# A change to a kernel

A Trainium2 kernel in raw Bass for eight cores. Each change is traced through the code before it is run; then its result is given, and at the end why.

## The inputs

From the reference program:

~~~python
kernel_name = 'mk_audio_tower_d1_tok_audfeat1024_r4_edd173'
~~~

The reference program's inputs, by name, type and shape, before any split over the cores:

~~~text
x: float32 [128, 250, 256]
L0_tok_w: float32 [256, 256]
L0_attn_time_maa_x: float32 [256]
L0_attn_time_maa_wkvrg: float32 [5, 256]
L0_attn_tm_w1: float32 [256, 160]
L0_attn_tm_w2: float32 [5, 32, 256]
L0_attn_time_decay: float32 [256]
L0_attn_td_w1: float32 [256, 64]
L0_attn_td_w2: float32 [64, 256]
L0_attn_time_faaaa: float32 [16, 16]
L0_attn_Wr: float32 [256, 256]
L0_attn_Wk: float32 [256, 256]
L0_attn_Wv: float32 [256, 256]
L0_attn_Wg: float32 [256, 256]
L0_attn_Wo: float32 [256, 256]
L0_attn_ln_w: float32 [256]
L0_attn_ln_b: float32 [256]
L0_ffn_combine_weights: float32 [2048, 8]
L0_ffn_top_idx: int32 [512, 8]
L0_ffn_W1: float32 [8, 256, 1024]
L0_ffn_b1: float32 [8, 1024]
L0_ffn_W2: float32 [8, 1024, 256]
L0_ffn_b2: float32 [8, 256]
~~~

## The kernel

This version passes the check below. Parts that the changes do not touch are left out, as marked.

~~~python
from contextlib import ExitStack
import concourse.bass as bass
from concourse import mybir
F32 = mybir.dt.float32
I32 = mybir.dt.int32
BF16 = mybir.dt.bfloat16
ALU = mybir.AluOpType
ACT = mybir.ActivationFunctionType
AX_X = mybir.AxisListType.X
P = 128
C = 256
NC = C // P
T = 125
B = 128
NCORES = 8
BL = B // NCORES
EPS = 1e-5
SIZES = (4, 4, 4, 4)
NG = len(SIZES)
assert sum(SIZES) == BL
STARTS = tuple(sum(SIZES[:g]) * T for g in range(NG))
GB = max(SIZES)
GT = GB * T
K = 16
HEADS = P // K
LORA = 32
NMIX = 5
DW = 64
UNITS = NC * K
BATCH = 4
BATCHES = UNITS // BATCH
QUAD = 32
VREP_RING, KV_RING, RING, RS_RING = 4, 3, 4, 10
PADS, MADE = 3, 6
E, CAP, FF, NTOK = 8, 512, 1024, 2048
NF = FF // P
TPE = CAP // P
NQ = E * NF
HID_RING, H_BANKS = 4, 2
EARLY = 5
MOE = "moe"
MSEQ = -(-NTOK // T)
MFULL = MSEQ // NCORES
MT = MFULL * T + NTOK - (MSEQ - 1) * T
MTILES = -(-MT // P)
PLACES = 104
PASSES = -(-MT // PLACES)
assert PLACES <= P
assert MSEQ == NCORES * MFULL + 1 and MT <= STARTS[NG - 2]
COL = {"maa_x": 0, "maa": NC, "decay": NC * 6, "u": NC * 7, "ln_w": NC * 8, "ln_b": NC * 9}
NPAR = NC * 10
AHEAD_SLOT = {"tok0": 17, "tok1": 18, "mean": 21, "var": 25}
AHEAD_STEP = {"diff": 10, "gate": 20, "cent": 23, "xn": 28, "sx": 28, "xxx": 30}
SOONER = {1: 8}
FRONT_SLOT = {"m": 0, "m4": 1, "td": 6, "ww0": 8, "ww1": 8, "k0": 10, "k1": 11, "v0": 13, "v1": 14, "r0": 15, "r1": 16,
              "g0": 22, "g1": 23,
              **{f"delta{f}{c}": (3, 5, 7, 9, 12)[f] for f in range(NMIX) for c in range(NC)}}
RUK_SLOT = {"ruk0": 24, "ruk1": 26}
SCAN_SLOT = {"var0": 27}
TAIL_SLOT = {"var1": 9, "out0": 18, "out1": 20}
TAKE_0, TAKE_1 = 23, 7
YLAG = 5
FRONT_BANKS, TAIL_BANKS = 5, 1
NORM_WALK, FIRST_STEP_WALK, STEP_LAG = NG, NG + 1, -2
NORM_SLOT = {"mean": 2, "var": 7, "turn0": 14, "turn1": 15, "turn2": 16}
GATHER_AT, TAKE_STEP, SCATTER_AT, LISTS_STEP = 1, 2, 4, 1
MATCH_STEP = 5
LAYER_LAG = 2
STEPS, STEP_SLOTS = 1, 1
def walks():
    def at(g):
        return g if 0 <= g < NG else None
    return [(at(s + 1), at(s), at(s - 1), at(s - 2)) for s in range(-1, NG + 3)]
def steps_of(n, u):
    at = (n - FIRST_STEP_WALK) * UNITS + u - STEP_LAG
    return [q for q in range(at * STEPS // STEP_SLOTS, (at + 1) * STEPS // STEP_SLOTS) if 0 <= q < NQ]
def ahead_at(step, g):
    return (AHEAD_SLOT | AHEAD_STEP)[step] - SOONER.get(g, 0)
def pe_uses(kind):
    uses = []
    for n, (ahead, front, scan, tail) in enumerate(walks()):
# ... lines 82 to 101 left out
FRONT_TURN = {(use, g): n for n, (_, _, use, g) in enumerate(pe_uses("front"))}
TAIL_TURN = {(use, g): n for n, (_, _, use, g) in enumerate(pe_uses("tail"))}
def value_of(u):
    return u % BATCH * (K // BATCH) + u % K // BATCH
def lora_rows(f):
    first = f * LORA if f < NMIX - 1 else (f - 1) * LORA
    return slice(first, first + LORA)
def wait(eng, sem, value):
    if value > 0:
        eng.wait_ge(sem, value)
def tower(nc, d):
    with ExitStack() as ctx:
        def sb(name, shape, dt=F32):
            return ctx.enter_context(nc.sbuf_tensor(name, shape, dt))
        def ps(name):
            return ctx.enter_context(nc.psum_tensor(name, [P, 512], F32))
        def sem(name):
            return ctx.enter_context(nc.semaphore(name))
# ... lines 120 to 123 left out
        td_w2 = sb("td_w2", [P, C])
        head_u = sb("head_u", [P, NC, P])
        head_mean = sb("head_mean", [P, P])
        head_to_value = sb("head_to_value", [P, P])
        value_sum = sb("value_sum", [P, K // BATCH, QUAD])
# ... lines 129 to 133 left out
        def ahead_part(first, chunks):
            return ahead_buf[:, first * GT:(first + chunks) * GT].rearrange("p (c n) -> p c n", n=GT)
# ... lines 136 to 146 left out
        x_f = sb("x_f", [P, NMIX, NC, GT])
        rk = m_buf[:, 0:NC * GT].rearrange("p (c n) -> p c n", n=GT)
        w_s = sb("w_s", [P, 2, NC, GB, T])
        k_s = sb("k_s", [P, 2, NC, GT])
        r_s = sb("r_s", [P, 2, NC, GB, T])
        v_f = sb("v_f", [P, 2, NC, GT])
        gate = sb("gate", [P, 2, NC, GT])
        y_now = sb("y_now", [P, 2, NC, GT])
        vrep = sb("vrep", [P, VREP_RING, GT])
        kv = sb("kv", [P, KV_RING, GT])
        state = sb("state", [P, RING, GT + 1])
        rs = sb("rs", [P, RS_RING, GT])
        y = sb("y", [P, 2, NC, GT])
        y_sq = sb("y_sq", [P, NC, GT])
        params = sb("params", [P, NPAR])
        ident = sb("ident", [P, P])
        slots = sb("slots", [P, P])
        slot_col = sb("slot_col", [P, 1])
# ... lines 165 to 169 left out
        row_of = sb("row_of", [P, E, E], BF16)
        pos8 = sb("pos8", [E, MT])
        scale8 = sb("scale8", [E, MT])
        pos_t = sb("pos_t", [P, MTILES, E])
        most8 = sb("most8", [E, 1])
        most = sb("most", [1, 1])
# ... lines 176 to 178 left out
        same = flat_f[:, 0:E * TPE * MT // 2].bitcast(BF16).rearrange("p (t n) -> p t n", n=MT)
# ... lines 180 to 190 left out
        o_rows = m_buf[:, 2 * C:4 * C].rearrange("p (s n) -> p s n", s=2)
        pick = sx[:].rearrange("p c n -> p (c n)")[:, 0:2 * MTILES * PLACES] \
            .rearrange("p (s j n) -> p s j n", s=2, j=MTILES)
        spread = xn[:].rearrange("p c b t -> p (c b t)")[:, 0:2 * MT].rearrange("p (s n) -> p s n", s=2)
        front_bank = [ps(f"front{n}") for n in range(FRONT_BANKS)]
        tail_bank = [ps(f"tail{n}") for n in range(TAIL_BANKS)]
        y_ps = [ps(f"y_ps{n}") for n in range(NC)]
        h_banks, o_bank, sum_banks = front_bank[0:H_BANKS], front_bank[2], front_bank[3:5]
        params_ready = sem("params_ready")
        lists_ready = sem("lists_ready")
        biases_ready = sem("biases_ready")
        picks_made = sem("picks_made")
        same_ready = sem("same_ready")
# ... lines 204 to 206 left out
        turned = sem("turned")
        turned_read = sem("turned_read")
# ... lines 209 to 247 left out
        xf_ready = sem("xf_ready")
        xw_ready = sem("xw_ready")
        decay_ready = sem("decay_ready")
        r_copied = sem("r_copied")
        vrep_loaded = [sem(f"vrep_loaded{n}") for n in range(VREP_RING)]
        kv_ready = sem("kv_ready")
        scanned = sem("scanned")
        rs_ready = sem("rs_ready")
        y_part = sem("y_part")
        y_read = sem("y_read")
        y_squared = sem("y_squared")
        yrstd_ready = sem("yrstd_ready")
        yn_ready = sem("yn_ready")
# ... lines 261 to 265 left out
        def place(use, g):
            if (use, g) in FRONT_TURN:
                turn, n = divmod(FRONT_TURN[use, g], FRONT_BANKS)
                return front_bank[n], turn, front_filled[n], front_read[n]
            turn, n = divmod(TAIL_TURN[use, g], TAIL_BANKS)
            return tail_bank[n], turn, tail_filled[n], tail_read[n]
        def bank_of(use, g):
            return place(use, g)[0]
        def read_sem(use, g):
            return place(use, g)[3]
        def free(eng, use, g):
            _, turn, _, read = place(use, g)
            wait(eng, read, turn)
        def filled(eng, use, g):
            _, turn, fill, _ = place(use, g)
            wait(eng, fill, turn + 1)
        def was_read(eng, use, g):
            _, turn, _, read = place(use, g)
            wait(eng, read, turn + 1)
        def cols(g):
            return MT if g == MOE else SIZES[g] * T
        def by_seq(ap):
            return ap.rearrange("p (b t) -> p b t", t=T)
        def moe_cols(g):
            return min(max(MT - STARTS[g], 0), cols(g))
        def stores(count):
            return sum(moe_cols(g) < cols(g) for g in range(max(count, 0)))
        w1_dram = d["W1"].rearrange("e (c p) f -> e p c f", p=P)
        w2_dram = d["W2"].rearrange("e (n p) c -> e p n c", p=P)
        def rows_of(j):
            return min(P, MT - j * P)
        def load_w1(eng, e):
            eng.dma_start(w1[:, e % 2], w1_dram[e % E]).then_inc(w_loaded[e % 2], 16)
        def load_w2(eng, e):
            eng.dma_start(w2[:, e % 2], w2_dram[e % E]).then_inc(w_loaded[e % 2], 16)
        def load_lists(eng, e):
            for wide, source in ((scale_wide, scale8), (pos_wide, pos8)):
                eng.dma_start(wide[:, e % 2, :],
                              source[e % E:e % E + 1, :].unsqueeze(1).to_broadcast([1, P, MT])) \
                    .then_inc(lists_wide[e % 2], 16)
        def if_overflow(engine):
            engine.wait_ge(flag_ready, 1)
            return engine.If(engine.value_load(overflow[0:1, 0:1], min_val=0, max_val=1) > 0)
        block = ctx.enter_context(nc.Block())
        def each_slot(eng_slot):
            for n, stages in enumerate(walks()):
                for u in range(UNITS):
                    eng_slot(n, u, *stages)
        def load_x(eng, g):
            eng.dma_start(x_in[:, :, 0:cols(g)], x_dram[:, :, STARTS[g]:STARTS[g] + cols(g)]).then_inc(x_loaded, 16)
        def load_square(eng, tile, name, done):
            eng.dma_start(tile[:], d[name].rearrange("(c p) n -> p c n", p=P)).then_inc(done, 16)
        SMALL = 1 + NMIX + 2 + 4
        def make_diff(engine, g):
            engine.tensor_tensor(diff[:, :, 0:cols(g)], x_in[:, 0:NC, 0:cols(g)], x_in[:, NC:2 * NC, 0:cols(g)],
                                 ALU.subtract).then_inc(diff_ready, 1)
        def make_sx(engine, g):
            for c in range(NC):
                last = engine.tensor_tensor(by_seq(sx[:, c, 0:cols(g)]), xn[:, c, 0:SIZES[g], 0:T],
                                            xn[:, c, 0:SIZES[g], 1:T + 1], ALU.subtract)
            last.then_inc(sx_ready, 1)
        @block.sync
        def _(sp):
# ... lines 329 to 331 left out
            sp.dma_start(own_w, d["own_w"]).then_inc(lists_ready, 16)
            sp.dma_start(ident[:], d["ident"]).then_inc(lists_ready, 16)
            load_square(sp, tm_w1, "tm_w1", small_ready)
            sp.wait_ge(zeroed, PADS)
            for f in range(NMIX):
                sp.dma_start(tm_w2[lora_rows(f), f, :], d["tm_w2"][f * LORA:(f + 1) * LORA, :]).then_inc(small_ready, 16)
            sp.dma_start(td_w1[:, :, 0:DW], d["td_w1"].rearrange("(c p) n -> p c n", p=P)).then_inc(small_ready, 16)
            sp.dma_start(td_w2[0:DW, :], d["td_w2"]).then_inc(small_ready, 16)
            load_square(sp, w_k, "Wk", big_ready)
            load_square(sp, w_r, "Wr", big_ready)
            sp.dma_start(slots[:], d["slots"]).then_inc(biases_ready, 16)
            sp.dma_start(slot_col[:], d["slot_col"]).then_inc(biases_ready, 16)
            sp.dma_start(b1[:], d["b1"].rearrange("p (e n) -> p e n", e=E)).then_inc(biases_ready, 16)
            sp.dma_start(b2[:], d["b2"]).then_inc(biases_ready, 16)
            def spread_values(u, g):
                c, v = u // K, value_of(u)
                if u == 0:
                    was_read(sp, "v0", g)
                    was_read(sp, "v1", g)
                wait(sp, kv_ready, g * UNITS + u - VREP_RING + 1)
                rows = v_f[v * HEADS:(v + 1) * HEADS, g % 2, c, 0:cols(g)]
                sp.dma_start(vrep[:, u % VREP_RING, 0:cols(g)], rows.unsqueeze(1).to_broadcast([HEADS, K, cols(g)])) \
                    .then_inc(vrep_loaded[u % VREP_RING], 16)
            def slot(n, u, ahead, front, scan, tail):
                if scan is not None:
                    spread_values(u, scan)
                if n == NORM_WALK and u == 8:
                    sp.wait_ge(xn_ready, NG)
                    sp.wait_ge(res_ready, NG)
                    filled(sp, "m4", NG - 1)
                    for e in range(2):
                        load_w2(sp, e)
                if n == NORM_WALK:
                    for e, use in enumerate(("r1", "g1")):
                        if u == FRONT_SLOT[use] + 3:
                            filled(sp, use, NG - 1)
                            load_w1(sp, e)
                if n == NORM_WALK and u == FRONT_SLOT["g1"] + 4:
                    sp.wait_ge(pos_ready, 1)
                    sp.wait_ge(moe_xn_ready, 1)
                    for e in range(2):
                        load_lists(sp, e)
                for q in steps_of(n, u):
                    e, step = divmod(q, NF)
                    if step == LISTS_STEP and 1 <= e < E - 1:
                        sp.wait_ge(spread_made, e)
                        load_lists(sp, e + 1)
            each_slot(slot)
            sp.wait_ge(moe_summed, NC)
            sp.dma_start(out_dram[:, :, 0:MT], h_moe[:]).then_inc(moe_stored, 16)
            sp.wait_ge(moe_stored, 16)
        @block.tensor
        def _(pe):
            pe.wait_ge(made, MADE)
            pe.wait_ge(tok_ready, 16)
            def dense(use, g, weights, moving):
                bank, _, fill, _ = place(use, g)
                free(pe, use, g)
                for i in range(NC):
                    last = nc.tensor.matmul(bank[:, 0:cols(g)], weights(i), moving(i)[:, 0:cols(g)],
                                            start=(i == 0), stop=(i == NC - 1))
                last.then_inc(fill, 1)
            def single(use, g, weights, moving):
                bank, _, fill, _ = place(use, g)
                free(pe, use, g)
                nc.tensor.matmul(bank[:, 0:cols(g)], weights, moving[:, 0:cols(g)], start=True, stop=True) \
                    .then_inc(fill, 1)
            def choose_rows():
                pe.wait_ge(picks_made, E + 1)
                for t in range(E * TPE):
                    if t % TPE == 0:
                        pe.wait_ge(same_ready, t // TPE + 1)
                    last = nc.tensor.matmul(y_ps[0][0:E, 0:MT], row_of[:, t // TPE, :], same[:, t, :],
                                            start=(t == 0), stop=(t == E * TPE - 1))
                last.then_inc(counted, 1)
            def turn_places():
                pe.wait_ge(pos_ready, 1)
                for j in range(MTILES):
                    rows = slice(j * P, j * P + rows_of(j))
                    nc.tensor.transpose(y_ps[1][0:rows_of(j), j * E:(j + 1) * E], pos8[:, rows], ident[0:E, 0:E])
                at = MTILES * E
                nc.tensor.transpose(y_ps[1][0:1, at:at + E], most8[:], ident[0:E, 0:E]).then_inc(turned, 1)
            def norm_use(use, g):
                bank, _, fill, _ = place(use, g)
                if use == "mean":
                    for group in range(NG):
                        if moe_cols(group):
                            was_read(pe, "out0", group)
                            was_read(pe, "out1", group)
                    dense(use, g, lambda i: mean_w[:], lambda i: h_moe[:, i, :])
                elif use == "var":
                    pe.wait_ge(moe_squared, 1)
                    dense(use, g, lambda i: mean_w[:], lambda i: moe_sq[:, i, :])
                else:
                    j = int(use[-1])
                    pe.wait_ge(moe_xn_ready, 1)
                    free(pe, use, g)
                    for i in range(NC):
                        last = nc.tensor.transpose(bank[0:rows_of(j), i * P:(i + 1) * P],
                                                   moe_xn[:, i, j * P:j * P + rows_of(j)], ident[:])
                    last.then_inc(fill, 1)
            def gather(e):
                pe.wait_ge(pick_ready, e + 1)
                if e == 0:
                    for j in range(MTILES):
                        was_read(pe, f"turn{j}", MOE)
                bank, _, fill, _ = place(f"gather{e}", MOE)
                free(pe, f"gather{e}", MOE)
                for i in range(NC):
                    for j in range(MTILES):
                        last = nc.tensor.matmul(bank[:, i * PLACES:(i + 1) * PLACES], x_rows[:, j, i * P:(i + 1) * P],
                                                pick[:, e % 2, j, :], start=(j == 0), stop=(j == MTILES - 1))
                last.then_inc(fill, 1)
            def first_layer(q):
                e, n = divmod(q, NF)
                if n == 0:
                    pe.wait_ge(w_loaded[e % 2], 32 * (e // 2 + 1))
                    was_read(pe, f"gather{e}", MOE)
                wait(pe, hid_ready, q - H_BANKS + 1)
                for i in range(NC):
                    last = nc.tensor.matmul(h_banks[q % H_BANKS][:, 0:PLACES], w1[:, e % 2, i, n * P:(n + 1) * P],
                                            x_got[:, e % 2, i * PLACES:(i + 1) * PLACES],
                                            start=(i == 0), stop=(i == NC - 1))
                last.then_inc(h_filled, 1)
            def second_layer(q):
                e, n = divmod(q, NF)
                pe.wait_ge(hid_ready, q + 1)
                if n == 0:
                    wait(pe, o_ready, e)
                nc.tensor.matmul(o_bank[0:PLACES, 0:C], hid[:, q % HID_RING, :], w2[:, e % 2, n, :],
                                 start=(n == 0), stop=(n == NF - 1)).then_inc(hid_used, 1)
            def scatter(e):
                if e == 0:
                    pe.wait_ge(biases_ready, 16 * 4)
                    for c in range(NC):
                        nc.tensor.matmul(sum_banks[c][:, 0:MT], b2[:, c * P:(c + 1) * P], scale8[:], start=True,
                                         stop=False, skip_group_check=True)
                pe.wait_ge(o_ready, e + 1)
                pe.wait_ge(spread_made, e + 1)
                for c in range(NC):
                    last = nc.tensor.matmul(sum_banks[c][:, 0:MT], o_rows[:, e % 2, c * P:(c + 1) * P],
                                            spread[:, e % 2, :], start=False, stop=True, skip_group_check=True)
                last.then_inc(scattered, 1)
            def expert_step(q):
                e, n = divmod(q, NF)
                if q == 0:
                    gather(0)
                first_layer(q)
                if n == GATHER_AT and e + 1 < E:
                    gather(e + 1)
                if q >= LAYER_LAG:
                    second_layer(q - LAYER_LAG)
                if n == SCATTER_AT and e > 0:
                    scatter(e - 1)
                if q == NQ - 1:
                    for late in range(NQ - LAYER_LAG, NQ):
                        second_layer(late)
                    scatter(e)
# ... lines 490 to 525 left out
            def tail_use(use, g):
                c = int(use[-1])
                if use in ("ruk0", "ruk1"):
                    was_read(pe, f"r{c}", g)
                    single(use, g, head_u[:, c, :], rk[:, c, :])
                elif use in ("var0", "var1"):
                    wait(pe, y_squared, g * NC + c + 1)
                    single(use, g, head_mean[:], y_sq[:, c, :])
                else:
                    wait(pe, z_ready, g * NC + NC)
                    dense(use, g, lambda i: w_o[:, i, c * P:(c + 1) * P], lambda i: y[:, g % 2, i, :])
            def sum_keys(b, g):
                c, j = divmod(b, K // BATCH)
                wait(pe, rs_ready, g * UNITS + (b + 1) * BATCH)
                if j == 0:
                    wait(pe, y_read, g * NC + c - 1)
                for q in range(BATCH):
                    u = b * BATCH + q
                    last = nc.tensor.matmul(y_ps[c][q * QUAD:(q + 1) * QUAD, 0:cols(g)], value_sum[:, j, :],
                                            rs[:, (g * UNITS + u) % RS_RING, 0:cols(g)], start=(j == 0),
                                            stop=(j == K // BATCH - 1))
                last.then_inc(y_part, 1)
            uses = [(n, slot, use, g, kind, f) for kind, f in (("front", front_use), ("tail", tail_use))
                    for n, slot, use, g in pe_uses(kind)]
            def slot(n, u, ahead, front, scan, tail):
                if n == 0 and u == AHEAD_SLOT["var"] + 1:
                    choose_rows()
                if n == 1 and u == FRONT_SLOT["m4"] + 1:
                    turn_places()
                b, off = divmod(u - YLAG, BATCH)
                if off == BATCH - 1:
                    if b >= 0 and scan is not None:
                        sum_keys(b, scan)
                    if b < 0 and tail is not None:
                        sum_keys(BATCHES + b, tail)
                for walk, at, use, g, kind, emit in uses:
                    if (walk, at) == (n, u):
                        if g != MOE:
                            emit(use, g)
                        elif kind == "front":
                            norm_use(use, g)
                for q in steps_of(n, u):
                    expert_step(q)
# ... lines 569 to 579 left out
        def _(dve):
            nc.vector.memset(tm_w2[:], 0.0).then_inc(zeroed, 1)
            nc.vector.memset(td_w1[:], 0.0).then_inc(zeroed, 1)
            nc.vector.memset(td_w2[:], 0.0).then_inc(zeroed, 1)
            nc.vector.memset(mean_w[:], 1.0 / C).then_inc(made, 1)
            nc.vector.memset(eps4[:], 4 * EPS).then_inc(made, 1)
# ... lines 586 to 590 left out
            def set_up():
# ... lines 592 to 597 left out
                by_head = w_v[:].rearrange("p i (o v h) -> p (i o) h v", o=NC, h=HEADS)
                nc.vector.tensor_reduce(w_v_sum[:], by_head, AX_X, ALU.add).then_inc(w_v_summed, 1)
                dve.wait_ge(w_v_summed, 1)
                for n in range(NC * NC):
# ... lines 602 to 605 left out
            def compare_lists(first, last_expert):
                if first == 0:
                    dve.wait_ge(lists_ready, 16 * 4)
                    nc.vector.tensor_copy(idx_f[:], idx[:]).then_inc(count_step, 1)
                    dve.wait_ge(count_step, 1)
                for t in range(first * TPE, last_expert * TPE):
                    last = nc.vector.tensor_scalar(same[:, t, :], ids, idx_f[:, t:t + 1], None, ALU.is_equal)
                    if t % TPE == TPE - 1:
                        last.then_inc(same_ready, 1)
            def place_rows():
                dve.wait_ge(counted, 1)
                count = y_ps[0][0:E, 0:MT]
                nc.vector.memset(ones8, 1.0).then_inc(count_step, 1)
                nc.vector.tensor_tensor(scale8[:], count, own_w, ALU.mult).then_inc(count_step, 1)
                nc.vector.tensor_scalar(present, count, 1.0, None, ALU.min).then_inc(count_step, 1)
                dve.wait_ge(count_step, 4)
                nc.vector.tensor_tensor_scan(places, ones8, present, 0.0, ALU.mult, ALU.add).then_inc(count_step, 1)
                dve.wait_ge(count_step, 5)
                nc.vector.tensor_tensor(places, places, present, ALU.mult).then_inc(count_step, 1)
                dve.wait_ge(count_step, 6)
                nc.vector.tensor_reduce(most8[:], places, AX_X, ALU.max)
                nc.vector.tensor_scalar(pos8[:], places, -1.0, None, ALU.add).then_inc(pos_ready, 1)
            def take_places():
                nc.vector.memset(pos_t[:], -1.0).then_inc(turned_read, 1)
                dve.wait_ge(turned, 1)
                dve.wait_ge(turned_read, 1)
                for j in range(MTILES):
                    rows = rows_of(j)
                    nc.vector.tensor_copy(pos_t[0:rows, j, :], y_ps[1][0:rows, j * E:(j + 1) * E])
                at = MTILES * E
                nc.vector.tensor_reduce(most[:], y_ps[1][0:1, at:at + E], AX_X, ALU.max).then_inc(turned_read, 1)
                dve.wait_ge(turned_read, 2)
                nc.vector.tensor_scalar(overflow[:], most[:], float(PLACES), None, ALU.is_gt).then_inc(flag_ready, 1)
            def make_pick(e):
                if e >= 2:
                    filled(dve, f"gather{e - 2}", MOE)
                for j in range(MTILES):
                    last = nc.vector.tensor_scalar(pick[:, e % 2, j, :], slots[:, 0:PLACES],
                                                   pos_t[:, j, e % E:e % E + 1], None,
                                                   ALU.is_equal)
                last.then_inc(pick_ready, 1)
            def make_spread(e):
                dve.wait_ge(lists_wide[e % 2], 32 * (e // 2 + 1))
                wait(dve, scattered, e - 1)
                nc.vector.scalar_tensor_tensor(spread[:, e % 2, :], pos_wide[:, e % 2, :], slot_col[:],
                                               scale_wide[:, e % 2, :], ALU.is_equal, ALU.mult) \
                    .then_inc(spread_made, 1)
            def expert_step(q):
                e, n = divmod(q, NF)
                if n == MATCH_STEP:
                    make_spread(e)
                    if e + 2 < E:
                        make_pick(e + 2)
            def multiply(u, g):
                c = u // K
                if u == 0:
                    was_read(dve, "k0", g)
                    was_read(dve, "k1", g)
                count = g * UNITS + u
                wait(dve, vrep_loaded[u % VREP_RING], 16 * (count // VREP_RING + 1))
                wait(dve, scanned, count - KV_RING + 1)
                nc.vector.tensor_tensor(kv[:, (g * UNITS + u) % KV_RING, 0:cols(g)], vrep[:, u % VREP_RING, 0:cols(g)],
                                        k_s[:, g % 2, c, 0:cols(g)], ALU.mult).then_inc(kv_ready, 1)
            def scan_unit(u, g):
                if u == 0:
                    wait(dve, decay_ready, g * NC + NC)
                wait(dve, kv_ready, g * UNITS + u + 1)
                wait(dve, rs_ready, g * UNITS + u + 1 - RING)
                w = w_s[:, g % 2, u // K, 0:SIZES[g]].rearrange("p b t -> p (b t)")
                nc.vector.tensor_tensor_scan(state[:, u % RING, 1:cols(g) + 1], w,
                                             kv[:, (g * UNITS + u) % KV_RING, 0:cols(g)],
                                             0.0, ALU.mult, ALU.add).then_inc(scanned, 1)
            def take_y(c, g):
                wait(dve, y_part, g * BATCHES + (c + 1) * (K // BATCH))
                if g > 1:
                    filled(dve, "out1", g - 2)
                nc.vector.tensor_tensor(y[:, g % 2, c, 0:cols(g)], y_ps[c][:, 0:cols(g)], y_now[:, g % 2, c, 0:cols(g)],
                                        ALU.add).then_inc(y_read, 1)
            def normalise(c, g):
                wait(dve, yrstd_ready, g * NC + c + 1)
                nc.vector.tensor_tensor(y[:, g % 2, c, 0:cols(g)], y[:, g % 2, c, 0:cols(g)], y_sq[:, c, 0:cols(g)],
                                        ALU.mult).then_inc(yn_ready, 1)
            def slot(n, u, ahead, front, scan, tail):
# ... lines 689 to 714 left out
                if n == FIRST_STEP_WALK and u == 0:
                    filled(dve, "ruk1", NG - 1)
                    nc.vector.memset(o_rows[P - QUAD:, :, :], 0.0).then_inc(outputs_padded, 1)
                for q in steps_of(n, u):
                    expert_step(q)
                if scan is not None:
                    multiply(u, scan)
                    if u >= 1:
                        scan_unit(u - 1, scan)
                if u == 0 and tail is not None:
                    scan_unit(UNITS - 1, tail)
                if scan is not None:
                    if u == TAKE_0:
                        take_y(0, scan)
                    if u == SCAN_SLOT["var0"] + 3:
                        normalise(0, scan)
                if tail is not None:
                    g = tail
                    if u == TAKE_1:
                        take_y(1, g)
# ... lines 735 to 757 left out
                if front is not None:
# ... lines 759 to 778 left out
                    for c in range(NC):
# ... lines 780 to 786 left out
                        if u == RUK_SLOT[f"ruk{c}"] + 1:
# ... lines 788 to 790 left out
                            nc.vector.tensor_tensor(y_now[:, g % 2, c, 0:cols(g)], bank_of(use, g)[:, 0:cols(g)],
                                                    v_f[:, g % 2, c, 0:cols(g)], ALU.mult).then_inc(read_sem(use, g), 1)
                if ahead is not None:
                    g = ahead
# ... lines 795 to 845 left out
        def _(pool):
            nc.gpsimd.memset(row_of[:], 0.0).then_inc(picks_made, 1)
            nc.gpsimd.memset(x_rows[:], 0.0).then_inc(rows_zeroed, 1)
            pool.wait_ge(picks_made, 1)
            for e in range(E):
                nc.gpsimd.memset(row_of[:, e, e:e + 1], 1.0).then_inc(picks_made, 1)
            pool.wait_ge(made, MADE)
            def read_state(u, g):
                wait(pool, scanned, g * UNITS + u + 1)
                if u == 0:
                    wait(pool, r_copied, g * NC + NC)
                wait(pool, y_part, (g * UNITS + u - RS_RING) // BATCH + 1)
                r = r_s[:, g % 2, u // K, 0:SIZES[g]].rearrange("p b t -> p (b t)")
                nc.gpsimd.tensor_tensor(rs[:, (g * UNITS + u) % RS_RING, 0:cols(g)], r,
                                        state[:, u % RING, 0:cols(g)], ALU.mult) \
                    .then_inc(rs_ready, 1)
            def slot(n, u, ahead, front, scan, tail):
                if scan is not None and u >= 2:
                    read_state(u - 2, scan)
                if u < 2 and tail is not None:
                    read_state(UNITS - 2 + u, tail)
                if ahead is not None:
                    g = ahead
                    if u == ahead_at("diff", g) and g > 0:
                        wait(pool, x_loaded, 16 * (g + 1))
                        wait(pool, h_ready, g)
                        make_diff(nc.gpsimd, g)
                    if u == ahead_at("sx", g) and g > 0:
                        wait(pool, xn_ready, g + 1)
                        make_sx(nc.gpsimd, g)
                if front is not None:
                    g = front
                    for f in range(1, NMIX):
                        if u == FRONT_SLOT[f"delta{f}0"] + 2:
                            was_read(pool, f"delta{f}0", g)
                            was_read(pool, f"delta{f}1", g)
                            for c in range(NC):
                                last = nc.gpsimd.tensor_tensor(by_seq(x_f[:, f, c, 0:cols(g)]),
                                                               by_seq(x_f[:, f, c, 0:cols(g)]),
                                                               xn[:, c, 0:SIZES[g], 1:T + 1], ALU.add)
                            last.then_inc(xf_ready, 1)
            each_slot(slot)
        @block.scalar
        def _(act):
            def tanh_tables():
                nc.scalar.preload_act_table_set("silu_and_others")
# ... lines 892 to 895 left out
            act.dma_start(head_mean[:], d["head_block"]).then_inc(small_ready, 16)
            act.dma_start(head_to_value[:], d["head_to_value"]).then_inc(small_ready, 16)
            act.dma_start(value_sum[:], d["value_sum"].rearrange("p (j m) -> p j m", m=QUAD)).then_inc(small_ready, 16)
            load_square(act, w_g, "Wg", big_ready)
            load_square(act, w_o, "Wo", big_ready)
            def exp_tables():
                nc.scalar.preload_act_table_set("natural_log_exp_and_others")
            act.wait_ge(made, MADE)
            def column(name, c):
                return params[:, COL[name] + c:COL[name] + c + 1]
            def inverse_root(out, use, g, eps, done, tables=False):
                if tables:
                    exp_tables()
                filled(act, use, g)
                nc.scalar.activation(out, bank_of(use, g)[:, 0:cols(g)], ACT.Ln, bias=eps[:]).then_inc(read_sem(use, g), 1)
                was_read(act, use, g)
                nc.scalar.activation(out, out, ACT.Exp, scale=-0.5).then_inc(done, 1)
            def square(c, g):
                wait(act, y_read, g * NC + c + 1)
                wait(act, yn_ready, (g - 1) * NC + c + 1)
                nc.scalar.activation(y_sq[:, c, 0:cols(g)], y[:, g % 2, c, 0:cols(g)], ACT.Square).then_inc(y_squared, 1)
            def take_rows(e):
                use = f"gather{e}"
                filled(act, use, MOE)
                if e >= 2:
                    act.wait_ge(h_filled, (e - 1) * NF)
                nc.scalar.copy(x_got[:, e % 2, :], bank_of(use, MOE)[:, 0:NC * PLACES]).then_inc(read_sem(use, MOE), 1)
            def take_outputs(e):
                act.wait_ge(hid_used, (e + 1) * NF)
                act.wait_ge(outputs_padded, 1)
                wait(act, scattered, e - 1)
                nc.scalar.copy(o_rows[0:PLACES, e % 2, :], o_bank[0:PLACES, 0:C]).then_inc(o_ready, 1)
            def gelu(q):
                e, n = divmod(q, NF)
                act.wait_ge(h_filled, q + 1)
                wait(act, hid_used, q - HID_RING + 1)
                nc.scalar.activation(hid[:, q % HID_RING, :], h_banks[q % H_BANKS][:, 0:PLACES], ACT.Gelu_apprx_tanh,
                                     bias=b1[:, e % E, n:n + 1]).then_inc(hid_ready, 1)
            def expert_step(q):
                e, n = divmod(q, NF)
                if q == 0:
                    act.wait_ge(biases_ready, 16 * 4)
                    take_rows(0)
                if n == TAKE_STEP and e > 0:
                    take_outputs(e - 1)
                gelu(q)
                if n == GATHER_AT + 1 and e + 1 < E:
                    take_rows(e + 1)
                if n == 0 and 0 < e < E - 1:
                    load_w1(act, e + 1)
                if n == TAKE_STEP and 0 < e < E - 1:
                    load_w2(act, e + 1)
                if q == NQ - 1:
                    take_outputs(e)
            def slot(n, u, ahead, front, scan, tail):
# ... lines 951 to 977 left out
                if tail is not None:
# ... lines 979 to 984 left out
                    for c in range(NC):
                        if u == (0, TAIL_SLOT["var1"] + 4)[c]:
                            wait(act, yn_ready, g * NC + c + 1)
                            nc.scalar.activation(y[:, g % 2, c, 0:cols(g)], y[:, g % 2, c, 0:cols(g)], ACT.Identity,
                                                 bias=column("ln_b", c), scale=column("ln_w", c)).then_inc(affine_ready, 1)
                    if u == TAIL_SLOT["out1"] + 3 and moe_cols(g) < cols(g):
                        was_read(act, "out0", g)
# ... lines 992 to 997 left out
                if front is not None:
# ... lines 999 to 1004 left out
                    if u == FRONT_SLOT["ww0"] + 1:
                        wait(act, scanned, (g - 1) * UNITS)
                        for c in range(NC):
                            use = f"ww{c}"
# ... lines 1009 to 1016 left out
                    for c in range(NC):
                        use = f"k{c}"
                        if u == FRONT_SLOT[use] + 1:
                            wait(act, kv_ready, (g - 1) * UNITS)
                            filled(act, use, g)
                            nc.scalar.copy(k_s[:, g % 2, c, 0:cols(g)], bank_of(use, g)[:, 0:cols(g)]) \
                                .then_inc(read_sem(use, g), 1)
                        use = f"v{c}"
                        if u == FRONT_SLOT[use] + 1:
                            filled(act, use, g)
                            nc.scalar.copy(v_f[:, g % 2, c, 0:cols(g)], bank_of(use, g)[:, 0:cols(g)]) \
                                .then_inc(read_sem(use, g), 1)
                        use = f"r{c}"
                        if u == FRONT_SLOT[use] + 1:
                            wait(act, rs_ready, (g - 1) * UNITS)
                            filled(act, use, g)
                            nc.scalar.copy(r_s[:, g % 2, c, 0:SIZES[g], 1:T],
                                           by_seq(bank_of(use, g)[:, 0:cols(g)])[:, :, 1:T]).then_inc(r_copied, 1)
                        use = f"g{c}"
# ... lines 1036 to 1074 left out
def core_sequences():
    rest = list(range(MSEQ, B))
    cores = []
    for j in range(NCORES):
        own = list(range(j * MFULL, (j + 1) * MFULL)) + ([MSEQ - 1] if j == 0 else [])
        cores.append(own + [rest.pop(0) for _ in range(BL - len(own))])
    return cores
def kernel(**inputs):
    import numpy as np
    import concourse.bacc as bacc
    from concourse.bass_utils import run_bass_kernel_spmd
    def get(name):
        return np.asarray(inputs[name])
    def columns(a):
        return a.reshape(-1, P).T
    attn = "L0_attn_"
    idx = get("L0_ffn_top_idx")
    if idx.dtype.itemsize == 8:
        idx = np.ascontiguousarray(idx).view(np.int32).reshape(CAP, E, 2)[:, :, 0]
    own = np.arange(P)
    by_value = np.arange(C).reshape(NC, HEADS, K).transpose(0, 2, 1).reshape(-1)
    shared = {
        "tok_w": get("L0_tok_w"), "Wr": get(attn + "Wr"), "Wk": get(attn + "Wk"), "Wv": get(attn + "Wv")[:, by_value],
        "Wg": get(attn + "Wg")[:, by_value], "Wo": get(attn + "Wo")[by_value], "tm_w1": get(attn + "tm_w1"),
        "tm_w2": get(attn + "tm_w2").reshape(NMIX * LORA, C), "td_w1": get(attn + "td_w1"),
        "td_w2": get(attn + "td_w2"),
        "params": np.concatenate([columns(get(attn + n)) for n in
                                  ("time_maa_x", "time_maa_wkvrg", "time_decay", "time_faaaa")]
                                 + [columns(get(attn + n)[by_value]) for n in ("ln_w", "ln_b")], 1),
        "head_block": (own[:, None] % HEADS == own % HEADS).astype(np.float32),
        "head_to_value": (own[:, None] // K == own % HEADS).astype(np.float32),
        "value_sum": (np.arange(QUAD) == np.arange(K // BATCH)[:, None] * HEADS + (own // K)[:, None, None])
        .astype(np.float32).reshape(P, -1),
        "idx": idx.reshape(TPE, P, E).transpose(1, 2, 0).reshape(P, E * TPE),
        "ident": np.eye(P, dtype=np.float32),
        "slots": np.ascontiguousarray(np.broadcast_to(own.astype(np.float32), (P, P))),
        "slot_col": own.astype(np.float32)[:, None],
        "b1": get("L0_ffn_b1").reshape(E, NF, P).transpose(2, 0, 1).reshape(P, E * NF),
        "b2": get("L0_ffn_b2"),
        "W1": get("L0_ffn_W1"), "W2": get("L0_ffn_W2"),
    }
    shared = {"in_" + name: np.ascontiguousarray(a) for name, a in shared.items()}
# ... lines 1117 to 1119 left out
    for seqs in cores:
# ... lines 1121 to 1124 left out
        in_maps.append({
            **shared,
            "in_x": np.ascontiguousarray(x[seqs].reshape(BL * T, 2, C).transpose(1, 2, 0)),
            "in_own_w": own_w,
            "in_ids": np.ascontiguousarray(np.broadcast_to(np.where(mine, tokens, -1).astype(np.float32), (P, MT))),
        })
    nc = bacc.Bacc("TRN2", target_bir_lowering=False, num_devices=1)
    d = {name[3:]: nc.dram_tensor(name, a.shape, mybir.dt.from_np(a.dtype), kind="ExternalInput").ap()
         for name, a in in_maps[0].items()}
    d["out"] = nc.dram_tensor("out", (C, BL * T), F32, kind="ExternalOutput").ap()
    tower(nc, d)
    r = run_bass_kernel_spmd(nc, in_maps, core_ids=list(range(NCORES)))
    out = np.empty((B, T, C), np.float32)
    for seqs, result in zip(cores, r.results):
        out[seqs] = result["out"].T.reshape(BL, T, C)
    return out
~~~

## The check

Each version is built for the chip and then run in the instruction-level simulator with its race detector on. The run must end, and the outputs must be finite and agree with the reference within bounds. A version can fail by a data race, a semaphore race, a deadlock, NaN or inf, wrong values, a read of memory that it has not written, or a refusal by the build. The simulator fills memory that was never written with NaN and refuses most reads of bytes that still belong to an earlier tile.

## Change 1, to the kernel above

~~~diff
--- before.py
+++ after.py
@@ -30,7 +30,7 @@
 BATCH = 4
 BATCHES = UNITS // BATCH
 QUAD = 32
-VREP_RING, KV_RING, RING, RS_RING = 4, 3, 4, 10
+VREP_RING, RING, RS_RING = 4, 4, 10
 PADS, MADE = 3, 6
 E, CAP, FF, NTOK = 8, 512, 1024, 2048
 NF = FF // P
@@ -153,7 +153,6 @@
         gate = sb("gate", [P, 2, NC, GT])
         y_now = sb("y_now", [P, 2, NC, GT])
         vrep = sb("vrep", [P, VREP_RING, GT])
-        kv = sb("kv", [P, KV_RING, GT])
         state = sb("state", [P, RING, GT + 1])
         rs = sb("rs", [P, RS_RING, GT])
         y = sb("y", [P, 2, NC, GT])
@@ -194,7 +193,8 @@
         spread = xn[:].rearrange("p c b t -> p (c b t)")[:, 0:2 * MT].rearrange("p (s n) -> p s n", s=2)
         front_bank = [ps(f"front{n}") for n in range(FRONT_BANKS)]
         tail_bank = [ps(f"tail{n}") for n in range(TAIL_BANKS)]
-        y_ps = [ps(f"y_ps{n}") for n in range(NC)]
+        y_ps = ps("y_ps")
+        kv = ps("kv")
         h_banks, o_bank, sum_banks = front_bank[0:H_BANKS], front_bank[2], front_bank[3:5]
         params_ready = sem("params_ready")
         lists_ready = sem("lists_ready")
@@ -251,6 +251,7 @@
         r_copied = sem("r_copied")
         vrep_loaded = [sem(f"vrep_loaded{n}") for n in range(VREP_RING)]
         kv_ready = sem("kv_ready")
+        v_stored = [[sem(f"v_stored{n}{c}") for c in range(NC)] for n in range(2)]
         scanned = sem("scanned")
         rs_ready = sem("rs_ready")
         y_part = sem("y_part")
@@ -345,12 +346,11 @@
             sp.dma_start(b2[:], d["b2"]).then_inc(biases_ready, 16)
             def spread_values(u, g):
                 c, v = u // K, value_of(u)
-                if u == 0:
-                    was_read(sp, "v0", g)
-                    was_read(sp, "v1", g)
+                if u % K == 0:
+                    sp.wait_ge(v_stored[g % 2][c], 16 * (g // 2 + 1))
                 wait(sp, kv_ready, g * UNITS + u - VREP_RING + 1)
-                rows = v_f[v * HEADS:(v + 1) * HEADS, g % 2, c, 0:cols(g)]
-                sp.dma_start(vrep[:, u % VREP_RING, 0:cols(g)], rows.unsqueeze(1).to_broadcast([HEADS, K, cols(g)])) \
+                rows = d["v_rows"][g % 2, c, v * HEADS:(v + 1) * HEADS, 0:cols(g)]
+                sp.dma_start(vrep[:, u % VREP_RING, 0:cols(g)], rows.unsqueeze(0).to_broadcast([K, HEADS, cols(g)])) \
                     .then_inc(vrep_loaded[u % VREP_RING], 16)
             def slot(n, u, ahead, front, scan, tail):
                 if scan is not None:
@@ -401,16 +401,16 @@
                 for t in range(E * TPE):
                     if t % TPE == 0:
                         pe.wait_ge(same_ready, t // TPE + 1)
-                    last = nc.tensor.matmul(y_ps[0][0:E, 0:MT], row_of[:, t // TPE, :], same[:, t, :],
+                    last = nc.tensor.matmul(y_ps[0:E, 0:MT], row_of[:, t // TPE, :], same[:, t, :],
                                             start=(t == 0), stop=(t == E * TPE - 1))
                 last.then_inc(counted, 1)
             def turn_places():
                 pe.wait_ge(pos_ready, 1)
                 for j in range(MTILES):
                     rows = slice(j * P, j * P + rows_of(j))
-                    nc.tensor.transpose(y_ps[1][0:rows_of(j), j * E:(j + 1) * E], pos8[:, rows], ident[0:E, 0:E])
+                    nc.tensor.transpose(y_ps[0:rows_of(j), j * E:(j + 1) * E], pos8[:, rows], ident[0:E, 0:E])
                 at = MTILES * E
-                nc.tensor.transpose(y_ps[1][0:1, at:at + E], most8[:], ident[0:E, 0:E]).then_inc(turned, 1)
+                nc.tensor.transpose(y_ps[0:1, at:at + E], most8[:], ident[0:E, 0:E]).then_inc(turned, 1)
             def norm_use(use, g):
                 bank, _, fill, _ = place(use, g)
                 if use == "mean":
@@ -538,10 +538,10 @@
                 c, j = divmod(b, K // BATCH)
                 wait(pe, rs_ready, g * UNITS + (b + 1) * BATCH)
                 if j == 0:
-                    wait(pe, y_read, g * NC + c - 1)
+                    wait(pe, y_read, g * NC + c)
                 for q in range(BATCH):
                     u = b * BATCH + q
-                    last = nc.tensor.matmul(y_ps[c][q * QUAD:(q + 1) * QUAD, 0:cols(g)], value_sum[:, j, :],
+                    last = nc.tensor.matmul(y_ps[q * QUAD:(q + 1) * QUAD, 0:cols(g)], value_sum[:, j, :],
                                             rs[:, (g * UNITS + u) % RS_RING, 0:cols(g)], start=(j == 0),
                                             stop=(j == K // BATCH - 1))
                 last.then_inc(y_part, 1)
@@ -614,7 +614,7 @@
                         last.then_inc(same_ready, 1)
             def place_rows():
                 dve.wait_ge(counted, 1)
-                count = y_ps[0][0:E, 0:MT]
+                count = y_ps[0:E, 0:MT]
                 nc.vector.memset(ones8, 1.0).then_inc(count_step, 1)
                 nc.vector.tensor_tensor(scale8[:], count, own_w, ALU.mult).then_inc(count_step, 1)
                 nc.vector.tensor_scalar(present, count, 1.0, None, ALU.min).then_inc(count_step, 1)
@@ -631,9 +631,9 @@
                 dve.wait_ge(turned_read, 1)
                 for j in range(MTILES):
                     rows = rows_of(j)
-                    nc.vector.tensor_copy(pos_t[0:rows, j, :], y_ps[1][0:rows, j * E:(j + 1) * E])
+                    nc.vector.tensor_copy(pos_t[0:rows, j, :], y_ps[0:rows, j * E:(j + 1) * E])
                 at = MTILES * E
-                nc.vector.tensor_reduce(most[:], y_ps[1][0:1, at:at + E], AX_X, ALU.max).then_inc(turned_read, 1)
+                nc.vector.tensor_reduce(most[:], y_ps[0:1, at:at + E], AX_X, ALU.max).then_inc(turned_read, 1)
                 dve.wait_ge(turned_read, 2)
                 nc.vector.tensor_scalar(overflow[:], most[:], float(PLACES), None, ALU.is_gt).then_inc(flag_ready, 1)
             def make_pick(e):
@@ -663,8 +663,8 @@
                     was_read(dve, "k1", g)
                 count = g * UNITS + u
                 wait(dve, vrep_loaded[u % VREP_RING], 16 * (count // VREP_RING + 1))
-                wait(dve, scanned, count - KV_RING + 1)
-                nc.vector.tensor_tensor(kv[:, (g * UNITS + u) % KV_RING, 0:cols(g)], vrep[:, u % VREP_RING, 0:cols(g)],
+                wait(dve, scanned, count)
+                nc.vector.tensor_tensor(kv[:, 0:cols(g)], vrep[:, u % VREP_RING, 0:cols(g)],
                                         k_s[:, g % 2, c, 0:cols(g)], ALU.mult).then_inc(kv_ready, 1)
             def scan_unit(u, g):
                 if u == 0:
@@ -673,13 +673,13 @@
                 wait(dve, rs_ready, g * UNITS + u + 1 - RING)
                 w = w_s[:, g % 2, u // K, 0:SIZES[g]].rearrange("p b t -> p (b t)")
                 nc.vector.tensor_tensor_scan(state[:, u % RING, 1:cols(g) + 1], w,
-                                             kv[:, (g * UNITS + u) % KV_RING, 0:cols(g)],
+                                             kv[:, 0:cols(g)],
                                              0.0, ALU.mult, ALU.add).then_inc(scanned, 1)
             def take_y(c, g):
                 wait(dve, y_part, g * BATCHES + (c + 1) * (K // BATCH))
                 if g > 1:
                     filled(dve, "out1", g - 2)
-                nc.vector.tensor_tensor(y[:, g % 2, c, 0:cols(g)], y_ps[c][:, 0:cols(g)], y_now[:, g % 2, c, 0:cols(g)],
+                nc.vector.tensor_tensor(y[:, g % 2, c, 0:cols(g)], y_ps[:, 0:cols(g)], y_now[:, g % 2, c, 0:cols(g)],
                                         ALU.add).then_inc(y_read, 1)
             def normalise(c, g):
                 wait(dve, yrstd_ready, g * NC + c + 1)
@@ -719,10 +719,7 @@
                     expert_step(q)
                 if scan is not None:
                     multiply(u, scan)
-                    if u >= 1:
-                        scan_unit(u - 1, scan)
-                if u == 0 and tail is not None:
-                    scan_unit(UNITS - 1, tail)
+                    scan_unit(u, scan)
                 if scan is not None:
                     if u == TAKE_0:
                         take_y(0, scan)
@@ -1026,6 +1023,10 @@
                             filled(act, use, g)
                             nc.scalar.copy(v_f[:, g % 2, c, 0:cols(g)], bank_of(use, g)[:, 0:cols(g)]) \
                                 .then_inc(read_sem(use, g), 1)
+                            wait(act, kv_ready, (g - 1) * UNITS)
+                            was_read(act, use, g)
+                            act.dma_start(d["v_rows"][g % 2, c, :, 0:cols(g)], v_f[:, g % 2, c, 0:cols(g)]) \
+                                .then_inc(v_stored[g % 2][c], 16)
                         use = f"r{c}"
                         if u == FRONT_SLOT[use] + 1:
                             wait(act, rs_ready, (g - 1) * UNITS)
@@ -1094,16 +1095,17 @@
     own = np.arange(P)
     by_value = np.arange(C).reshape(NC, HEADS, K).transpose(0, 2, 1).reshape(-1)
     shared = {
-        "tok_w": get("L0_tok_w"), "Wr": get(attn + "Wr"), "Wk": get(attn + "Wk"), "Wv": get(attn + "Wv")[:, by_value],
+        "tok_w": get("L0_tok_w"), "Wr": get(attn + "Wr")[:, by_value], "Wk": get(attn + "Wk")[:, by_value], "Wv": get(attn + "Wv")[:, by_value],
         "Wg": get(attn + "Wg")[:, by_value], "Wo": get(attn + "Wo")[by_value], "tm_w1": get(attn + "tm_w1"),
         "tm_w2": get(attn + "tm_w2").reshape(NMIX * LORA, C), "td_w1": get(attn + "td_w1"),
-        "td_w2": get(attn + "td_w2"),
+        "td_w2": get(attn + "td_w2")[:, by_value],
         "params": np.concatenate([columns(get(attn + n)) for n in
-                                  ("time_maa_x", "time_maa_wkvrg", "time_decay", "time_faaaa")]
-                                 + [columns(get(attn + n)[by_value]) for n in ("ln_w", "ln_b")], 1),
+                                  ("time_maa_x", "time_maa_wkvrg")]
+                                 + [columns(get(attn + n).reshape(-1)[by_value]) for n in
+                                    ("time_decay", "time_faaaa", "ln_w", "ln_b")], 1),
         "head_block": (own[:, None] % HEADS == own % HEADS).astype(np.float32),
-        "head_to_value": (own[:, None] // K == own % HEADS).astype(np.float32),
-        "value_sum": (np.arange(QUAD) == np.arange(K // BATCH)[:, None] * HEADS + (own // K)[:, None, None])
+        "head_to_value": (own[:, None] % HEADS == own % HEADS).astype(np.float32),
+        "value_sum": (np.arange(QUAD) == np.arange(K // BATCH)[:, None] * HEADS + (own % HEADS)[:, None, None])
         .astype(np.float32).reshape(P, -1),
         "idx": idx.reshape(TPE, P, E).transpose(1, 2, 0).reshape(P, E * TPE),
         "ident": np.eye(P, dtype=np.float32),
@@ -1131,6 +1133,7 @@
     nc = bacc.Bacc("TRN2", target_bir_lowering=False, num_devices=1)
     d = {name[3:]: nc.dram_tensor(name, a.shape, mybir.dt.from_np(a.dtype), kind="ExternalInput").ap()
          for name, a in in_maps[0].items()}
+    d["v_rows"] = nc.dram_tensor("v_rows", (2, NC, P, GT), F32, kind="Internal").ap()
     d["out"] = nc.dram_tensor("out", (C, BL * T), F32, kind="ExternalOutput").ap()
     tower(nc, d)
     r = run_bass_kernel_spmd(nc, in_maps, core_ids=list(range(NCORES)))
~~~

### Trace

1. The diff, in order.
   - Constants: `KV_RING` is dropped.
   - SBUF `kv` [P, 3, 500] is dropped. PSUM `y_ps` goes from two banks to one, and a PSUM tensor `kv` is added.
   - `v_stored` is added, 2 by 2 semaphores.
   - `spread_values` reads DRAM `d["v_rows"]` as [K, HEADS, cols] and waits on `v_stored`.
   - `choose_rows`, `turn_places`, `place_rows`, `take_places`, `sum_keys` and `take_y` index the single `y_ps`. `sum_keys` waits for `y_read` at `g * NC + c`.
   - `multiply` waits `scanned` at `count`. `scan_unit` reads `kv[:, 0:cols(g)]`, and the DVE slot calls `scan_unit(u)` right after `multiply(u)`.
   - ACT stores `v_f` to `v_rows`.
   - The host permutes Wr, Wk, td_w2, time_decay and time_faaaa, and changes `head_to_value` and `value_sum`. `v_rows` is an Internal DRAM tensor (2, 2, 128, 500).

2. PSUM space. There are 5 front banks, 1 tail, 1 `y_ps` and 1 `kv`: 8 banks of 2 KiB, which is all of them. `kv` uses 500 fp32 = 2000 bytes, inside one bank. SBUF shrinks by 6000 bytes per partition.

3. Operand legality. `multiply` reads `vrep` and `k_s` from SBUF and writes fp32 to PSUM, a 4-byte dtype. `scan_unit` reads `w` from SBUF and `kv` from PSUM, one PSUM tensor input. The Trainium skill's PSUM page says a second PSUM input would read as zeros; there is none here. `take_y` has `y_ps` in PSUM and `y_now` in SBUF. GpSimd's `read_state` reads only `r_s` and `state`, both SBUF. DMAs touch `v_f`, `vrep` and DRAM only.

4. Can `kv` be overwritten while a scan reads it? For count 0, `wait(dve, scanned, 0)` is skipped, and `kv_ready` becomes 1. `scan_unit(0)` waits `kv_ready` 1 and raises `scanned` to 1. For count 1 the multiply waits `scanned` 1. For g=1, u=16, count 48, it waits 48, meaning units 0..47 are scanned. For the last, count 127, it waits 127. Write and read alternate under completed semaphores in both directions, so the same-engine hazard of unfenced DVE operations is covered too.

5. Does the earlier scan create a circular wait? `scan_unit(u)` waits `rs_ready` at count-3, so unit count-4 must be read. At count 23 that is 20, units 0..19. Pool's unit 19 waits `y_part` (19-10)//4+1 = 3, given by batches 0..2 at PE slots 8, 12, 16. Batch 2 needs `rs_ready` 12. Nothing there needs DVE slot 23. `decay_ready` is now needed in slot 0 rather than slot 1 of the scan walk. Its increment is in left-out lines, and ww0's visible guard stands in the preceding front walk. The removed `scan_unit(UNITS - 1, tail)` only moves unit 31 earlier, so waits on `scanned` at multiples of 32 are met sooner.

6. `sum_keys` on one bank. UNITS=32, BATCHES=8. Batch b runs at slot 4b+8, so b=3 is at 20, b=4 at 24, b=6 at slot 0 and b=7 at slot 4 of the tail walk.
   - c=0, g=0 waits `y_read` 0, skipped.
   - b=4, g=0 waits `y_read` 1, given by `take_y(0, 0)` at DVE slot 23, which itself waits `y_part` 4 (b=3, slot 20).
   - b=0, g=1 waits 2, given by `take_y(1, 0)` at slot 7, which waits `y_part` 8 (b=7, slot 4).
   - b=4, g=3 waits 7, given by `take_y(0, 3)`.
   The PE never starts on the bank before the DVE read has completed, and the read begins only after all four accumulating batches. No bank collision arises.

7. Could those tighter waits deadlock? For PE slot 8 to proceed, DVE must finish slot 7 of that walk. DVE `scan_unit(7, g)` needs `rs_ready` 32g+4. Pool unit 32g+3 needs `y_part` (32g-7)//4+1 = 8g-1, which is b=6 at PE slot 0. In walk 5 the DVE also runs expert steps. Slot 7 is q=9, and q=5 needs `lists_wide` from walk 4 and gather 0 from PE q=0. At slot 23, q=25; q=21 needs `scattered` 1, from PE q=12 at slot 10, and gather 2 from q=9. Every PE supplier named sits in an earlier PE slot. Some `slot` lines of DVE and ACT are left out and are not judged.

8. Routing uses of the merged bank. `choose_rows` writes `y_ps[0:8, 0:298]`. `place_rows` reads it for `scale8` and `present`, then waits `count_step` 4 before going on, and `pos_ready` follows. `turn_places` waits `pos_ready` 1, so the counts have been read before the transposes overwrite columns 0..31. Is anything of the counts read after that? `scale8` and `present` hold what is kept of them, and `take_places` reads only the transposed columns, after `turned`.

9. Next, `take_places` against `sum_keys(0, 0)`, which formerly wrote the other bank. `sum_keys(0, 0)` is at walk 2, slot 8, and waits `rs_ready` 4, hence `scanned` 4, hence DVE progress through `scan_unit(3, 0)` at walk 2, slot 3. `take_places` ends with `dve.wait_ge(turned_read, 2)`, so if it is issued before those scans its reads are complete first. Its call lies in left-out slot lines. `turn_places` is at walk 1, slot 2, a whole walk earlier, and no printed line puts the take later. This link is not fully visible.

10. The value path. ACT copies bank to `v_f[:, g % 2, c]`, then `was_read(act, use, g)` waits for that copy's own increment, then the DMA stores it and adds 16 to `v_stored[g % 2][c]`. SP at u=0 waits `v_stored[g%2][0]`, at u=16 `[1]`, with 16*(g//2+1): 16, 16, 32, 32 for g=0..3. All 500 columns and 128 rows are written before being read.

11. Reuse at g=2. Is `v_rows[0]` still being read from g=0? The store waits `kv_ready` 32, so all 32 multiplies of g=0 ran after their `vrep_loaded` counts, so those DMAs have landed. Is `v_f[:, 0]` rewritten while its g=0 store is in flight? The v copy precedes the new wait, but the k0 and k1 copies at slots 11 and 12 already wait `kv_ready` 32 on the same ACT stream. That implies SP passed both `v_stored` waits, so both stores finished. Two stores on one semaphore are therefore never in flight together; no semaphore race. `vrep` reuse keeps its wait of `kv_ready` at count-3.

12. Layout. `by_value` puts feature c*128+h*16+k at c*128+k*8+h. Partition p now holds key p//8 of head p%8. The broadcast [16, 8, cols] puts row h of value v at partition k*8+h: head p%8, matching. Destination `vrep` has the same 128 rows. k, r, decay (td_w2 columns and time_decay) and u all take the same permutation, and params keep the order of `COL`.

13. Sums. `value_sum` sends p to column j*8+p%8. For u=5: q=1, j=1, value 5, output row 32+8+h = 40+h = 5*8+h, correct. For u=31: q=3, j=3, value 15, row 96+24+h = 120+h. `head_to_value` p%8 == m%8 sums r·u·k over a head's keys for each value row. `set_up`, which forms `head_u`, is partly left out, but the printed `w_v_sum` view is over value columns, unchanged. Wo and ln rows stay in value order.

14. Weighing. Space, operands, the single `kv`, the alternating `y_ps`, the DRAM round trip and the permutation all close on printed lines. The riskiest new access is `sum_keys` reusing the one `y_ps` bank. It is closed by `wait(pe, y_read, g * NC + c)` for the taken sums, and for the routing data by the chain through `scanned` and `rs_ready`, given an early `take_places`. The forecast is that the version passes, with the unseen placement as the remaining doubt.

Verdict before the run: it passes the check (chance of passing: 87 in 100).

### Result

The version passed the check. It also gave the right result on a Trainium2 chip.

## Why change 1 passed

A near version failed with a semaphore race:

~~~text
SemaphoreRace: Activation (I-4343) increments semaphore 169:v_stored1 from 16 to 32 and is not ordered after SP (I-102)'s wait for it >= 16, which can be met by Activation (I-4296) (incremented it to 16) and also by this update: on hardware the wait may pass after either.
~~~

From that version to this one:

~~~diff
--- before.py
+++ after.py
@@ -252,5 +252,5 @@
         vrep_loaded = [sem(f"vrep_loaded{n}") for n in range(VREP_RING)]
         kv_ready = sem("kv_ready")
-        v_stored = [sem(f"v_stored{c}") for c in range(NC)]
+        v_stored = [[sem(f"v_stored{n}{c}") for c in range(NC)] for n in range(2)]
         scanned = sem("scanned")
         rs_ready = sem("rs_ready")
@@ -348,5 +348,5 @@
                 c, v = u // K, value_of(u)
                 if u % K == 0:
-                    sp.wait_ge(v_stored[c], 16 * (g + 1))
+                    sp.wait_ge(v_stored[g % 2][c], 16 * (g // 2 + 1))
                 wait(sp, kv_ready, g * UNITS + u - VREP_RING + 1)
                 rows = d["v_rows"][g % 2, c, v * HEADS:(v + 1) * HEADS, 0:cols(g)]
@@ -1027,5 +1027,5 @@
                             was_read(act, use, g)
                             act.dma_start(d["v_rows"][g % 2, c, :, 0:cols(g)], v_f[:, g % 2, c, 0:cols(g)]) \
-                                .then_inc(v_stored[c], 16)
+                                .then_inc(v_stored[g % 2][c], 16)
                         use = f"r{c}"
                         if u == FRONT_SLOT[use] + 1:
~~~

The easiest place to break is the new round trip of `v_f` through `v_rows`. The front walk of g=1 is the scan walk of g=0. There ACT issues the g=1 store of c=1 at slot 15, guarded by `wait(act, kv_ready, (g - 1) * UNITS)`, which is 0 and so skipped. SP waits for the g=0 value rows of c=1 at u=16 of that same walk, and nothing orders the g=1 store after that wait or after the g=0 store's increment.

In the near version both stores raised `v_stored[c]`. The message shows the result: SP's wait for >= 16 could be met by I-4296, or by I-4343 raising 16 to 32. Each store adds 16 and ACT issues them in group order, so these are the g=0 and g=1 stores of c=1. That a wait two unordered increments can meet is a race comes from the message. The DMA page gives the reason: increments of two DMAs in flight on one semaphore mix, so the count does not say which data landed.

`.then_inc(v_stored[g % 2][c], 16)` gives neighbouring groups separate semaphores. The next user of the same one is g+2. Its store waits `kv_ready` 32 at g=2 and 64 at g=3. That count needs all `vrep` loads of the group two earlier, hence SP past both its `v_stored` waits for that group. `16 * (g // 2 + 1)` then asks 16, 16, 32, 32.

The single `y_ps` is held by `wait(pe, y_read, g * NC + c)`, the single `kv` by `wait(dve, scanned, count)`.

The trace in hindsight. The forecast was right. Step 11 decided it: it tied the g=2 store to `kv_ready` 32 and from there to SP's passed waits, and concluded that two stores on one semaphore are never in flight together. It did not show the g=0 and g=1 overlap that makes the parity index necessary. Steps 4 and 6 closed the single `kv` and `y_ps` banks with counts that recompute.

Steps 5, 7, 9 and 13 touched left-out lines: the `decay_ready` increment, parts of the DVE and ACT slots, the call of `take_places`, and `set_up`. The passing check, with the race detector on, settles those doubts for the simulator, and the separate chip run gave the right result.

To carry over. When a double-buffered DMA store gets a completion semaphore, check whether the next group's store can be issued before both the reader's wait for the current group and the completion of that group's store. If it can, give each buffer half its own semaphore, and confirm that reuse two groups later is ordered after that wait or after the increments it counted.
